# A change to a kernel

A Trainium2 kernel in Tile. Each change is traced through the code before it is run; then its result is given, and at the end why.

## The inputs

From the reference program:

~~~python
kernel_name = 'mk_decoder_postln_d2_seqx_r4_9e67c5'
~~~

The reference program's inputs, by name, type and shape:

~~~text
x: float32 [16, 128, 256]
ctx_1024: float32 [16, 128, 256]
fside_BxSxS2_0: float32 [16, 128, 128]
mask_SxS2_ik0: int32 [128, 128]
L0_attn_gate_norm_w: float32 [256]
L0_attn_gate_w: float32 [8, 256]
L0_attn_shared_gate_w: float32 [1024, 256]
L0_attn_shared_down_w: float32 [256, 512]
L0_attn_expert_gate_w: float32 [8, 1024, 256]
L0_attn_expert_down_w: float32 [8, 256, 512]
L0_xattn_Wq: float32 [256, 256]
L0_xattn_bq: float32 [256]
L0_xattn_Wk: float32 [256, 256]
L0_xattn_bk: float32 [256]
L0_xattn_Wv: float32 [256, 256]
L0_xattn_bv: float32 [256]
L0_xattn_Wo: float32 [256, 256]
L0_xattn_bo: float32 [256]
L0_xattn_distance_scaling: float32 []
L0_ffn_kernel: float32 [256, 256]
L0_ffn_bias: float32 [256]
L0_ffn_a: float32 [256, 16]
L0_ffn_b: float32 [16, 256]
L1_attn_norm_w: float32 [256]
L1_attn_in_proj_w: float32 [256, 1288]
L1_attn_conv_w: float32 [768, 4]
L1_attn_conv_b: float32 [768]
L1_attn_dt_bias: float32 [8]
L1_attn_A_log: float32 [8]
L1_attn_D: float32 [8]
L1_attn_ssm_norm_w: float32 [512]
L1_attn_out_proj_w: float32 [512, 256]
L1_attn_scorer_w1: float32 [256, 64]
L1_attn_scorer_w2: float32 [64, 1]
L1_attn_summ_w: float32 [256, 64]
L1_attn_q_w: float32 [256, 64]
L1_attn_k_w: float32 [64, 64]
L1_attn_v_w: float32 [64, 256]
L1_attn_gate_w: float32 [512, 256]
L1_xattn_W_q: float32 [256, 1024]
L1_xattn_W_k: float32 [256, 1024]
L1_xattn_W_v: float32 [256, 1024]
L1_xattn_W_o: float32 [1024, 256]
L1_ffn_gate_w: float32 [8, 256]
L1_ffn_w_gate: float32 [8, 1024, 256]
L1_ffn_w_up: float32 [8, 1024, 256]
L1_ffn_w_down: float32 [8, 256, 1024]
~~~

## The kernel

This version passes the check below. Parts that the changes do not touch are left out, as marked.

~~~python
from contextlib import ExitStack
from types import SimpleNamespace
import concourse.bass as bass
import concourse.tile as tile
from concourse import mybir
from concourse.masks import make_identity
F32 = mybir.dt.float32
F16 = mybir.dt.float16
BF16 = mybir.dt.bfloat16
I32 = mybir.dt.int32
U32 = mybir.dt.uint32
AF = mybir.ActivationFunctionType
ALU = mybir.AluOpType
AX = mybir.AxisListType
PSUM = bass.MemoryType.PSUM
DRAM = bass.MemoryType.DRAM
P = 128
NB = 16
D = 256
KD = D // P
MAGIC = 12582912.0
class Kernel:
    def __init__(self, tc, ins, ctx):
        self.tc, self.nc, self.ins = tc, tc.nc, ins
        nc = self.nc
        self.const = ctx.enter_context(tc.tile_pool(name="const", bufs=1))
# ... lines 27 to 31 left out
        self.ones = self.new(self.const, [P, P], F32, "ones")
# ... lines 33 to 43 left out
        self.mhalf = self.new(self.const, [P, 16], F32, "mhalf")
        nc.gpsimd.memset(self.mhalf, -0.5)
        self.iota = self.new(self.const, [P, 64], F32, "iota")
# ... lines 47 to 50 left out
    def new(self, pool, shape, dtype, tag, bufs=None):
        return pool.tile(shape, dtype, name=tag, tag=tag, bufs=bufs)
    def load(self, pool, name, shape, src=None, rearr=None, **kw):
        t = self.new(pool, shape, F32, name)
        src = self.ins[name] if src is None else src
        self.nc.sync.dma_start(t, src.rearrange(rearr, **kw) if rearr else src)
        return t
    def rows(self, pool, name, n):
        t = self.new(pool, [P, n], F32, name)
        self.nc.sync.dma_start(t, self.ins[name].partition_broadcast(P))
        return t
    def rsqrt(self, pool, out, sums, scale, eps, tag):
        n = out.shape[-1]
        t = self.new(pool, [P, n], F32, tag)[: out.shape[0]]
        self.nc.gpsimd.tensor_scalar(t, sums, scale, eps, ALU.mult, ALU.add)
        self.nc.gpsimd.tensor_tensor(out, t, self.mhalf[: out.shape[0], :n], ALU.pow)
    def layernorm(self, pool, out, r):
        nc = self.nc
        st = self.new(pool, [P, 6], F32, "ln_st")
        nc.vector.bn_stats(st, r)
        mv = self.new(pool, [P, 2], F32, "ln_mv")
        nc.vector.bn_aggr(mv, st)
        rs = self.new(pool, [P, 1], F32, "ln_rs")
        self.rsqrt(pool, rs, mv[:, 1:2], 1.0, 1e-5, "ln_t")
        nc.vector.tensor_scalar(out, r, mv[:, 0:1], rs, ALU.subtract, ALU.mult)
    def transposed(self, ps, dst, tiles, tag, scale=None):
        nc = self.nc
        for k in range(dst.shape[1]):
            pt = self.new(ps, [P, 512], F32, tag)
            for i, t in enumerate(tiles):
                nc.tensor.transpose(pt[:, i * P:(i + 1) * P], t[:, k * P:(k + 1) * P], self.ident)
            n = len(tiles) * P
            if scale is not None:
                nc.vector.tensor_scalar(dst[:, k, :], pt[:, :n], scale[:, k:k + 1], None, ALU.mult)
            else:
                nc.scalar.copy(dst[:, k, :], pt[:, :n])
NE = 8
CAP = 320
FF = 512
PAIR = 2 * CAP
NT = NE * CAP // P
QW = D // 2 + 4
def stage0(K, ahead):
    tc, nc = K.tc, K.nc
    x = K.x
    with ExitStack() as ctx:
        wp = ctx.enter_context(tc.tile_pool(name="s0_w", bufs=2))
        keep = ctx.enter_context(tc.tile_pool(name="s0_keep", bufs=1))
        work = ctx.enter_context(tc.tile_pool(name="s0_work", bufs=2))
        small = ctx.enter_context(tc.tile_pool(name="s0_small", bufs=4))
        dram = ctx.enter_context(tc.tile_pool(name="s0_dram", bufs=1, space=DRAM))
        ps = ctx.enter_context(tc.tile_pool(name="s0_ps", bufs=2, space=PSUM))
        for b in range(NB):
            nc.sync.dma_start(x[b], K.ins["x"][b])
        magic = K.new(keep, [P, 1], F32, "magic")
        nc.vector.memset(magic, MAGIC)
        parts = K.new(keep, [P, 2], F32, "parts")
        nc.vector.memset(parts[:, 0:1], 1.0 / (D * 2 * FF))
        nc.vector.memset(parts[:, 1:2], 1.0 / (D * FF))
        def weights(e):
            w = K.new(wp, [P, 3, 4 * D], F32, "w")
            nc.sync.dma_start(w[:, :2, :], K.ins["w_gate"][e].rearrange("(k p) n -> p k n", p=P))
            nc.sync.dma_start(
                w[:, 2, :].rearrange("p (k n) -> p k n", n=D), K.ins["w_down"][e].rearrange("(k p) n -> p k n", p=P),
            )
            wf = w.rearrange("p k n -> p (k n)")
            gate, down = slice(0, 2 * 4 * D), slice(2 * 4 * D, 3 * 4 * D)
            acc = K.new(small, [P, 2], F32, "w_acc")
            q = K.new(wp, [P, 3, 4 * D], BF16, "q", bufs=5)
            qf = q.rearrange("p k n -> p (k n)")
            nc.scalar.activation(qf[:, gate], wf[:, gate], AF.Abs, accum_out=acc[:, 0:1])
            nc.vector.tensor_reduce(acc[:, 1:2], wf[:, down], AX.X, ALU.add, apply_absolute_value=True)
            tot = K.new(ps, [P, 2], F32, "ps_o")
            nc.tensor.matmul(tot, K.ones, acc, start=True, stop=True)
            mean = K.new(small, [P, 2], F32, "w_mean")
            nc.vector.tensor_tensor(mean, tot, parts, ALU.mult)
            nc.vector.tensor_scalar(mean, mean, 1e-5, None, ALU.max)
            s = K.new(small, [P, 2], F32, "w_s")
            nc.vector.reciprocal(s, mean)
            back = K.new(small, [P, 2], F32, "w_back", bufs=10)
            nc.vector.tensor_scalar(back, mean, 1.0 / 127.0, None, ALU.mult)
            nc.scalar.activation(wf[:, gate], wf[:, gate], AF.Identity, scale=s[:, 0:1], bias=magic)
            nc.scalar.activation(wf[:, down], wf[:, down], AF.Identity, scale=s[:, 1:2], bias=magic)
            nc.vector.tensor_scalar(qf, wf, MAGIC, 1.0, ALU.subtract, ALU.min)
            nc.vector.tensor_scalar(qf, qf, -1.0, None, ALU.max)
            return q, q[:, 2, :].rearrange("p (k n) -> p k n", n=D), back
        ss = K.new(keep, [P, NB], F32, "ss")
# ... lines 138 to 142 left out
        shared = weights(NE)
# ... lines 144 to 153 left out
        xq = K.new(keep, [P, NB, QW], I32, "xq")
        nc.vector.memset(xq[:, :, D // 2:], 0)
        for b in range(NB):
            t = K.new(work, [P, FF], F32, "m_sg", bufs=3)[:, :D]
            nc.vector.tensor_scalar(t, x[b], rs_bit[:, b:b + 1], sc[:, b:b + 1], ALU.mult, ALU.mult)
            nc.vector.tensor_scalar(xq[:, b, :D // 2].bitcast(BF16), t, MAGIC, MAGIC, ALU.add, ALU.subtract)
        nc.vector.tensor_copy(xq[:, :, D // 2:D // 2 + 1].bitcast(F32), a.unsqueeze(2))
        gw = K.load(keep, "gate_wT", [P, KD, NE], rearr="(k p) e -> p k e", p=P)
        gn = K.load(keep, "gate_norm_w", [P, KD], rearr="(k p) -> p k", p=P)
        for k in range(KD):
            nc.vector.tensor_scalar(gw[:, k, :], gw[:, k, :], gn[:, k:k + 1], None, ALU.mult)
        lg_ps = K.new(ps, [P, NB, NE], F32, "ps_o")
        for b in range(NB):
            if b % 4 == 0:
                xT = K.new(work, [P, KD, 4 * P], F32, "xT")
                nc.scalar.dma_start(xT, K.ins["xT"].rearrange("(k p) n -> p k n", p=P)[:, :, b * P:(b + 4) * P])
            for k in range(KD):
                nc.tensor.matmul(
                    lg_ps[:, b, :], xT[:, k, b % 4 * P:(b % 4 + 1) * P], gw[:, k, :],
                    start=(k == 0), stop=(k == KD - 1),
                )
        W3 = [P, NB, NE]
        def over(v):
            return v.unsqueeze(2).to_broadcast(W3)
        pr = K.new(keep, W3, F32, "pr")
        nc.vector.tensor_tensor(pr, lg_ps, over(rs_gate), ALU.mult)
        softmax8(K, small, pr)
        W4 = [P, NB, NE, NE]
        before = K.new(keep, [P, NE, NE], F32, "before")
        nc.gpsimd.affine_select(
            out=before, in_=K.ones[:, :NE * NE].rearrange("p (e j) -> p e j", j=NE),
            compare_op=ALU.is_gt, fill=0.0, base=0, pattern=[[1, NE], [-1, NE]], channel_multiplier=0,
        )
        me, other = pr.unsqueeze(3).to_broadcast(W4), pr.unsqueeze(2).to_broadcast(W4)
        gt, eq = (
            K.new(work, [P, 5, FF], F32, "m_h")[:, :2, :].rearrange("p a (b e j) -> p (a b) e j", e=NE, j=NE)
            for _ in range(2)
        )
        nc.vector.tensor_tensor(gt, other, me, ALU.is_gt)
        nc.vector.tensor_tensor(eq, other, me, ALU.is_equal)
        nc.vector.tensor_tensor(eq, eq, before.unsqueeze(1).to_broadcast(W4), ALU.mult)
        nc.vector.tensor_tensor(gt, gt, eq, ALU.add)
        rank = K.new(keep, W3, F32, "rank")
        nc.vector.tensor_reduce(rank, gt, AX.X, ALU.add)
        sel = K.new(keep, W3, F32, "sel")
        nc.vector.tensor_scalar(sel, pr, 0.0, None, ALU.is_gt)
        top = K.new(keep, W3, F32, "top")
        nc.vector.tensor_scalar(top, rank, 2.0, None, ALU.is_lt)
        nc.vector.tensor_tensor(sel, sel, top, ALU.mult)
        first = K.new(keep, [P, NE, NB], F32, "first")
        nc.vector.memset(first, 1.0)
        nc.vector.memset(first[:, :, 0:1], 0.0)
        sel_e = sel.rearrange("p b e -> p e b")
        sofar = K.new(keep, [P, NE, NB], F32, "sofar")
        nc.vector.tensor_copy(sofar, sel_e)
        run = K.new(keep, [P, NE, NB], F32, "run")
        nc.vector.tensor_tensor_scan(
            run.rearrange("p e b -> p (e b)"), first.rearrange("p e b -> p (e b)"),
            sofar.rearrange("p e b -> p (e b)"), 0.0, ALU.mult, ALU.add,
        )
        nc.vector.tensor_tensor(run, run, sofar, ALU.subtract)
        cum = K.new(ps, [P, NE, NB], F32, "ps_o")
        nc.tensor.matmul(cum, K.upper, sofar, start=True, stop=False)
        nc.tensor.matmul(cum, K.ones, run, start=False, stop=True)
# ... lines 218 to 222 left out
        wk = K.new(keep, W3, F32, "wk")
        nc.vector.tensor_tensor(wk, pr, kept, ALU.mult)
        at = K.new(keep, [P, NE], F32, "at")
# ... lines 226 to 229 left out
        row = K.new(keep, W3, F32, "row")
# ... lines 231 to 235 left out
        y_dram = K.new(dram, [NE * CAP, D], F32, "y_dram")
        xq_dram = K.new(dram, [NB * P, QW], I32, "xq_dram")
        nc.sync.dma_start(xq_dram.rearrange("(b p) c -> p b c", p=P), xq)
        place = K.new(keep, [P, P], BF16, "place")
        nc.gpsimd.iota(
            place, pattern=[[1, P]], base=0, channel_multiplier=0, allow_small_or_imprecise_dtypes=True,
        )
        number = K.new(keep, [P, 2, NB], BF16, "number")
        nc.gpsimd.iota(
            number[:, 0, :], pattern=[[0, NB]], base=0, channel_multiplier=1, allow_small_or_imprecise_dtypes=True,
        )
        nc.gpsimd.iota(
            number[:, 1, :], pattern=[[P, NB]], base=0, channel_multiplier=0, allow_small_or_imprecise_dtypes=True,
        )
        who = K.new(ps, [P, 2, NT], F32, "ps_o")
        idx, wt = [], []
        for k in range(2):
            is_k = K.new(small, W3, F32, "is_k", bufs=2)
            nc.vector.tensor_scalar(is_k, rank, float(k), None, ALU.is_equal)
            t = K.new(small, W3, F32, "pick", bufs=2)
            nc.vector.tensor_tensor(t, is_k, row, ALU.mult)
            f = K.new(small, [P, NB], F32, "idx_f")
            nc.vector.tensor_reduce(f, t, AX.X, ALU.add)
            i = K.new(keep, [P, NB], U32, f"idx{k}")
            nc.vector.tensor_copy(i, f)
            t = K.new(small, W3, F32, "pick", bufs=2)
            nc.vector.tensor_tensor(t, is_k, wk, ALU.mult)
            w = K.new(keep, [P, NB], F32, f"wt{k}")
            nc.vector.tensor_reduce(w, t, AX.X, ALU.add)
            idx.append(i)
            wt.append(w)
            lost = K.new(small, [P, NB], F32, "lost")
            nc.vector.tensor_scalar(lost, w, 0.0, float(NT * P), ALU.is_equal, ALU.mult)
            nc.vector.tensor_tensor(lost, lost, f, ALU.add)
            i = K.new(small, [P, NB], I32, "row_i")
            nc.vector.tensor_copy(i, lost)
            j = K.new(small, [P, 2, NB], I32, "row_j")
            nc.vector.tensor_scalar(j[:, 0, :], i, P - 1, None, ALU.bitwise_and)
            nc.vector.tensor_scalar(j[:, 1, :], i, 7, None, ALU.logical_shift_right)
# ... lines 275 to 298 left out
        nc.vector.tensor_tensor(whose, whose, who[:, 1, :], ALU.add)
        token = K.new(keep, [P, NT], U32, "token")
        nc.vector.tensor_copy(token, whose)
        def mlp(tiles, rows, factor, bg, bd, done):
            T = len(tiles)
            xqT = K.new(work, [P, 10, P], BF16, "xqT")
            for t0 in range(0, T, 4):
                n = min(4, T - t0)
                pt = K.new(ps, [P, 8, P], BF16, "ps_t")
                for t in range(n):
                    for k in range(KD):
                        nc.tensor.transpose(pt[:, 2 * t + k, :], rows(t0 + t)[:, k * P:(k + 1) * P], K.identb)
                nc.scalar.copy(xqT[:, 2 * t0:2 * (t0 + n), :], pt[:, :2 * n, :])
            s1 = K.new(small, [P, T], F32, "m_s1")
            nc.vector.tensor_tensor(s1, factor, bg, ALU.mult)
            h = K.new(work, [P, 5, FF], F32, "m_h")
            ss = K.new(small, [P, 5], F32, "m_ss")
            am = K.new(small, [P, 5], F32, "m_am")
            for t in range(T):
                pg = K.new(ps, [P, FF], F32, "ps_g")
                py = K.new(ps, [P, FF], F32, "ps_y")
                for j, dst in enumerate((pg, py)):
                    for part, w in tiles[t]:
                        for k in range(KD):
                            nc.tensor.matmul(
                                dst[part, :], xqT[:, 2 * t + k, part], w[0][:, k, FF * j:FF * j + FF],
                                start=(k == 0), stop=(k == KD - 1),
                            )
                sg = K.new(work, [P, FF], F32, "m_sg", bufs=3)
                nc.scalar.activation(sg, pg, AF.Silu, scale=s1[:, t:t + 1])
                nc.vector.scalar_tensor_tensor(h[:, t, :], py, s1[:, t:t + 1], sg, ALU.mult, ALU.mult)
                nc.scalar.activation(sg, h[:, t, :], AF.Square, accum_out=ss[:, t:t + 1])
                nc.vector.tensor_reduce(am[:, t:t + 1], h[:, t, :], AX.X, ALU.max, apply_absolute_value=True)
            rs = K.new(small, [P, 5], F32, "m_rs")
            K.rsqrt(small, rs[:, :T], ss[:, :T], 1.0 / FF, 1e-8, "m_rt")
            a2 = K.new(small, [P, 5], F32, "m_a2")
            nc.vector.tensor_tensor(a2[:, :T], am[:, :T], rs[:, :T], ALU.mult)
            nc.vector.tensor_scalar(a2[:, :T], a2[:, :T], 1e-5, None, ALU.max)
            s2 = K.new(small, [P, 5], F32, "m_s2")
            nc.vector.reciprocal(s2[:, :T], a2[:, :T])
            nc.vector.scalar_tensor_tensor(s2[:, :T], rs[:, :T], 127.0, s2[:, :T], ALU.mult, ALU.mult)
            s3 = K.new(small, [P, 5], F32, "m_s3")
            nc.vector.tensor_tensor(s3[:, :T], a2[:, :T], bd, ALU.mult)
            for t in range(T):
                if t % 2:
                    nc.scalar.activation(h[:, t, :], h[:, t, :], AF.Identity, scale=s2[:, t:t + 1], bias=magic)
                else:
                    nc.vector.tensor_scalar(h[:, t, :], h[:, t, :], s2[:, t:t + 1], MAGIC, ALU.mult, ALU.add)
                pt = K.new(ps, [P, 4, P], F32, "ps_t")
                for k in range(4):
                    nc.tensor.transpose(pt[:, k, :], h[:, t, k * P:(k + 1) * P], K.ident)
                hT = K.new(work, [P, 4, P], BF16, "m_hT", bufs=3)
                if t % 2:
                    nc.vector.tensor_scalar(hT, pt, MAGIC, None, ALU.subtract)
                else:
                    nc.scalar.activation(hT, pt, AF.Identity, bias=unmagic)
                po = K.new(ps, [P, D], F32, "ps_o")
                for part, w in tiles[t]:
                    for k in range(4):
                        nc.tensor.matmul(po[part, :], hT[:, k, part], w[1][:, k, :], start=(k == 0), stop=(k == 3))
                done(t, po, s3[:, t:t + 1])
        unmagic = K.new(keep, [P, 1], F32, "unmagic")
        nc.vector.memset(unmagic, -MAGIC)
        every = slice(0, P)
        ahead()
        ready = {}
        def shared4(g):
            def add(t, po, s):
                b = 4 * g + t
                nc.vector.scalar_tensor_tensor(x[b], po, s, x[b], ALU.mult, ALU.add)
            ab = a[:, 4 * g:4 * g + 4]
            mlp(
                [[(every, shared)]] * 4, lambda t: xq[:, 4 * g + t, :D // 2].bitcast(BF16), ab,
                shared[2][:, 0:1].to_broadcast([P, 4]), shared[2][:, 1:2].to_broadcast([P, 4]), add,
            )
        def routed2(j):
            mine = slice(PAIR * j, PAIR * j + PAIR)
            xe = K.new(work, [P, 5, QW], I32, "xe", bufs=4)
            for t in range(5):
                nc.gpsimd.indirect_dma_start(
                    out=xe[:, t, :], out_offset=None, in_=xq_dram[:],
                    in_offset=bass.IndirectOffsetOnAxis(ap=token[:, 5 * j + t:5 * j + t + 1], axis=0),
                )
            w0, w1 = ready.pop(2 * j), ready.pop(2 * j + 1)
            backs = []
            for i in range(2):
                t = K.new(small, [P, 5], F32, f"m_b{i}")
                nc.vector.tensor_copy(t[:, 0:2], w0[2][:, i:i + 1].to_broadcast([P, 2]))
                nc.vector.tensor_copy(t[:, 2:4], w1[2][:, i:i + 1].to_broadcast([P, 2]))
                nc.vector.tensor_copy(t[:64, 4:5], w0[2][:64, i:i + 1])
                nc.vector.tensor_copy(t[64:, 4:5], w1[2][64:, i:i + 1])
                backs.append(t)
            y = K.new(work, [P, 5, D], F32, "y", bufs=3)
            def put(t, po, s):
                if t % 2:
                    nc.vector.tensor_scalar(y[:, t, :], po, s, None, ALU.mult)
                else:
                    nc.scalar.mul(y[:, t, :], po, s)
            mlp(
                [[(every, w0)]] * 2 + [[(every, w1)]] * 2 + [[(slice(0, 64), w0), (slice(64, P), w1)]],
                lambda t: xe[:, t, :D // 2].bitcast(BF16),
                xe[:, :, D // 2:D // 2 + 1].bitcast(F32).rearrange("p t c -> p (t c)"), *backs, put,
            )
            nc.sync.dma_start(y_dram[mine, :].rearrange("(t p) c -> p t c", p=P), y)
        for g in range(4):
            shared4(g)
            if g % 2:
                ready[g // 2] = weights(g // 2)
        for j in range(NE // 2):
            for e in (2 * j + 2, 2 * j + 3):
                if e < NE:
                    ready[e] = weights(e)
            routed2(j)
        for b in range(NB):
            if b % 2 == 0:
                g = K.new(work, [P, 5, D], F32, "y", bufs=3)
            for k in range(2):
                gk = g[:, 2 * (b % 2) + k, :]
                nc.gpsimd.indirect_dma_start(
                    out=gk, out_offset=None, in_=y_dram[:],
                    in_offset=bass.IndirectOffsetOnAxis(ap=idx[k][:, b:b + 1], axis=0),
                )
                nc.vector.scalar_tensor_tensor(x[b], gk, wt[k][:, b:b + 1], x[b], ALU.mult, ALU.add)
            K.layernorm(small, x[b], x[b])
def softmax8(K, small, pr):
    nc = K.nc
    m = K.new(small, [P, NB], F32, "sm_m")
    nc.vector.tensor_reduce(m, pr, AX.X, ALU.max)
    nc.vector.tensor_tensor(pr, pr, m.unsqueeze(2).to_broadcast([P, NB, NE]), ALU.subtract)
    nc.scalar.activation(pr, pr, AF.Exp)
    s = K.new(small, [P, NB], F32, "sm_s")
    nc.vector.tensor_reduce(s, pr, AX.X, ALU.add)
    nc.vector.reciprocal(s, s)
    nc.vector.tensor_tensor(pr, pr, s.unsqueeze(2).to_broadcast([P, NB, NE]), ALU.mult)
NH = 16
HD = 16
# ... lines 435 to 437 left out
        K.load(pool, n, [P, KD, D], rearr="(k p) n -> p k n", p=P)
# ... lines 439 to 441 left out
        K.load(pool, n, [P, KD], rearr="(k p) -> p k", p=P) for n in ("l0x_bq", "l0x_bk", "l0x_bv")
# ... lines 443 to 447 left out
def stage1(K, w, ctxT):
    tc, nc = K.tc, K.nc
    x = K.x
    with ExitStack() as ctx:
        keep = ctx.enter_context(tc.tile_pool(name="s1_keep", bufs=1))
        grp = ctx.enter_context(tc.tile_pool(name="s1_grp", bufs=2))
        work = ctx.enter_context(tc.tile_pool(name="s1_work", bufs=2))
        small = ctx.enter_context(tc.tile_pool(name="s1_small", bufs=4))
        ps = ctx.enter_context(tc.tile_pool(name="s1_ps", bufs=2, space=PSUM))
# ... lines 457 to 467 left out
        nc.gpsimd.iota(pi, pattern=[[0, 1]], base=0, channel_multiplier=1)
        nc.vector.tensor_scalar(pi, pi, 4, 1, ALU.logical_shift_right, ALU.bitwise_and)
        mine = K.new(keep, [P, 2], F32, "mine")
# ... lines 471 to 491 left out
        xT, qT, kT, s, oT = {}, {}, {}, {}, {}
        def turn(g):
            xT[g] = K.new(grp, [P, KD, 512], F32, "xT")
            K.transposed(ps, xT[g], x[4 * g:4 * g + 4], "ps_m")
        def queries(g):
            qT[g] = K.new(grp, [P, KD, 512], F32, "qT")
            for c in range(KD):
                pq = K.new(ps, [P, 512], F32, "ps_m")
                for k in range(KD):
                    nc.tensor.matmul(pq, w.q[:, k, c * P:(c + 1) * P], xT[g][:, k, :], start=(k == 0), stop=(k == 1))
                nc.scalar.activation(qT[g][:, c, :], pq, AF.Identity, scale=HD ** -0.5, bias=bq[:, c:c + 1])
        def keys(g, c):
            if c == 0:
                kT[g] = K.new(grp, [P, KD, 2, 512], F32, "kT")
            pk = K.new(ps, [P, 512], F32, "ps_m")
            for k in range(KD):
                nc.tensor.matmul(
                    pk, w.k[:, k, c * P:(c + 1) * P], ctxT[:, k, g * 512:g * 512 + 512], start=(k == 0), stop=(k == 1),
                )
            for j in range(2):
                nc.scalar.activation(
                    kT[g][:, c, j, :], pk, AF.Identity, scale=mine[:, j:j + 1], bias=bk[:, c, j:j + 1],
                )
        def values(b):
            pv = K.new(ps, [P, NH // 2, 2, HD], F32, "ps_m")
            for k in range(KD):
                nc.tensor.matmul(pv, ctxT[:, k, b * P:(b + 1) * P], w.v[:, k, :], start=(k == 0), stop=(k == 1))
            for j in range(2):
                nc.vector.tensor_copy(
                    vals[b % 3].rearrange("p (h i) j d -> p h i j d", i=2)[:, :, j, j, :], pv[:, :, j, :],
                )
        def weights(b):
            g, i = divmod(b, 4)
            at = slice(i * P, i * P + P)
            s[b] = K.new(work, [P, 4, 2, 2, P], F32, "s", bufs=3)
            pss = [K.new(ps, [P, 2, 2, 2, P], F32, "ps_s") for _ in range(2)]
            for c in range(KD):
                for r in range(4):
                    rows = slice(32 * r, 32 * r + 32)
                    nc.tensor.matmul(
                        pss[r // 2][:, r % 2, c, :, :], qT[g][rows, c, at], kT[g][rows, c, :, at],
                        start=True, stop=True,
                    )
            for h in range(2):
                half = s[b][:, 2 * h:2 * h + 2, :, :, :].rearrange("p r c j k -> p (r c j) k")
                nc.vector.tensor_tensor(
                    half, pss[h].rearrange("p r c j k -> p (r c j) k"),
                    bias[:, b, :].unsqueeze(1).to_broadcast([P, 8, P]), ALU.add,
                )
                m = K.new(small, [P, 8], F32, "m")
                nc.vector.tensor_reduce(m, half, AX.X, ALU.max, negate=True)
                for i in range(8):
                    nc.scalar.activation(half[:, i, :], half[:, i, :], AF.Exp, bias=m[:, i:i + 1])
        def turn_weights(b):
            for r in range(4):
                sr = s[b][:, r, :, :, :].rearrange("p c j k -> p (c j) k")
                pt = K.new(ps, [P, 4, P], F32, "ps_t", bufs=1)
                for i in range(4):
                    nc.tensor.transpose(pt[:, i, :], sr[:, i, :], K.ident)
                if r % 2:
                    nc.vector.tensor_copy(sr, pt)
                else:
                    nc.scalar.copy(sr, pt)
# ... lines 555 to 575 left out
        def finish(b):
            py = K.new(ps, [P, D], F32, "ps_m")
            for k in range(KD):
                nc.tensor.matmul(py, oT[b][:, k, :], w.o[:, k, :], start=(k == 0), stop=(k == 1))
            r = K.new(work, [P, D], F32, "r")
            nc.gpsimd.tensor_tensor(r, x[b], bo, ALU.add)
            nc.vector.tensor_tensor(r, r, py, ALU.add)
            K.layernorm(small, x[b], r)
# ... lines 584 to 609 left out
def load2(K, pool):
    w = SimpleNamespace()
    w.kernel = K.load(pool, "l0f_kernel", [P, KD, D], rearr="(k p) n -> p k n", p=P)
    w.aT = K.load(pool, "l0f_aT", [16, D])
    w.b = K.load(pool, "l0f_b", [16, D])
    w.bias = K.rows(pool, "l0f_bias", D)
    return w
def stage2(K, wts):
    tc, nc = K.tc, K.nc
    x = K.x
    with ExitStack() as ctx:
        work = ctx.enter_context(tc.tile_pool(name="s2_work", bufs=3))
        small = ctx.enter_context(tc.tile_pool(name="s2_small", bufs=4))
        ps = ctx.enter_context(tc.tile_pool(name="s2_ps", bufs=2, space=PSUM))
        w = wts.kernel
        am = K.new(small, [P, 1], F32, "am")
        nc.vector.tensor_reduce(am, w, AX.XY, ALU.max, apply_absolute_value=True)
        amT = K.new(ps, [1, P], F32, "ps_a")
        nc.tensor.transpose(amT, am, K.ident)
        top = K.new(small, [1, 1], F32, "top")
# ... lines 630 to 654 left out
SH = 8
SP = 64
DI = SH * SP
NST = 128
CONV = DI + 2 * NST
CG = CONV // P
TAPS = 4
SLOTS = 50
SUM = 64
# ... lines 664 to 680 left out
def stage3(K, w):
    tc, nc = K.tc, K.nc
    with ExitStack() as ctx:
        keep = ctx.enter_context(tc.tile_pool(name="s3_keep", bufs=1))
# ... lines 685 to 696 left out
def ssm(K, w, m):
    tc, nc = K.tc, K.nc
    x = K.x
    with ExitStack() as ctx:
        grp = ctx.enter_context(tc.tile_pool(name="s3_grp", bufs=2))
        work = ctx.enter_context(tc.tile_pool(name="s3_work", bufs=2))
        small = ctx.enter_context(tc.tile_pool(name="s3_small", bufs=2))
        ps = ctx.enter_context(tc.tile_pool(name="s3_ps", bufs=2, space=PSUM))
        ss = K.new(grp, [P, NB], F32, "ss", bufs=1)
# ... lines 706 to 708 left out
        rs = K.new(grp, [P, NB], F32, "rs", bufs=1)
        K.rsqrt(small, rs, ss, 1.0 / D, 1e-5, "rs_t")
        for g in range(4):
# ... lines 712 to 736 left out
            W = [P, 4, SH]
# ... lines 738 to 836 left out
def memory(K, w, m):
    tc, nc = K.tc, K.nc
    x = K.x
    with ExitStack() as ctx:
        one = ctx.enter_context(tc.tile_pool(name="s3m_one", bufs=1))
        work = ctx.enter_context(tc.tile_pool(name="s3m_work", bufs=2))
        small = ctx.enter_context(tc.tile_pool(name="s3m_small", bufs=4))
        dram = ctx.enter_context(tc.tile_pool(name="s3m_dram", bufs=1, space=DRAM))
        ps = ctx.enter_context(tc.tile_pool(name="s3m_ps", bufs=2, space=PSUM))
# ... lines 846 to 851 left out
        row = K.new(one, [P, NB, P], F32, "row")
# ... lines 853 to 856 left out
        rank = K.new(one, [P, NB], F32, "rank")
# ... lines 858 to 879 left out
        nc.tensor.matmul(ptot, K.ones, sums, start=True, stop=True)
# ... lines 881 to 884 left out
        some = K.new(small, [P, 1], F32, "some")
        nc.vector.tensor_scalar(some, count, 0.0, None, ALU.is_gt)
        nc.vector.tensor_tensor(cond, cond, some, ALU.mult)
        iota = K.iota[:, :SLOTS]
# ... lines 889 to 909 left out
        W = [P, NB, SLOTS]
# ... lines 911 to 958 left out
HK = 64
NC = NH * HK // P
def load4(K, pool):
    w = SimpleNamespace()
    w.q, w.k, w.v = (
        K.load(pool, n, [P, KD, NH * HK], rearr="(k p) n -> p k n", p=P)
        for n in ("l1x_W_q", "l1x_W_k", "l1x_W_v")
    )
    w.o = K.load(pool, "l1x_W_o", [P, NC, D], rearr="(k p) n -> p k n", p=P)
    w.mask = K.new(pool, [P, P], I32, "mask")
    K.nc.sync.dma_start(w.mask, K.ins["mask"])
    return w
def stage4(K, w, ctxT):
    tc, nc = K.tc, K.nc
    x = K.x
    with ExitStack() as ctx:
        keep = ctx.enter_context(tc.tile_pool(name="s4_keep", bufs=1))
        grp = ctx.enter_context(tc.tile_pool(name="s4_grp", bufs=2))
        work = ctx.enter_context(tc.tile_pool(name="s4_work", bufs=2))
        small = ctx.enter_context(tc.tile_pool(name="s4_small", bufs=4))
        ps = ctx.enter_context(tc.tile_pool(name="s4_ps", bufs=2, space=PSUM))
# ... lines 980 to 982 left out
        G = 2
        n = G * P
        xT, qT, kT, v, s, oT = {}, {}, {}, {}, {}, {}
        def turn(g):
            xT[g] = K.new(grp, [P, KD, n], F32, "xT")
            pt = K.new(ps, [P, KD, n], F32, "ps_m")
            for k in range(KD):
                for i in range(G):
                    nc.tensor.transpose(pt[:, k, i * P:(i + 1) * P], x[G * g + i][:, k * P:(k + 1) * P], K.ident)
            nc.scalar.copy(xT[g], pt)
        def project(dst, wt, src, scale):
            for c in range(0, NC, 2):
                pq = K.new(ps, [P, 2, n], F32, "ps_m")
                for j in range(2):
                    at = slice((c + j) * P, (c + j + 1) * P)
                    for k in range(KD):
                        nc.tensor.matmul(pq[:, j, :], wt[:, k, at], src[:, k, :], start=(k == 0), stop=(k == KD - 1))
                nc.vector.tensor_scalar(dst[:, c:c + 2, :], pq, scale, None, ALU.mult)
        def queries(g):
            qT[g] = K.new(grp, [P, NC, n], F32, "qT")
            project(qT[g], w.q, xT[g], HK ** -0.5)
        def keys(g):
            kT[g] = K.new(grp, [P, NC, n], F32, "kT")
            project(kT[g], w.k, ctxT[:, :, g * n:g * n + n], 1.0)
        def values(b):
            v[b] = K.new(work, [P, NH, HK], F32, "v", bufs=3)
            for j in range(2):
                pv = K.new(ps, [P, 512], F32, "ps_m")
                for k in range(KD):
                    nc.tensor.matmul(
                        pv, ctxT[:, k, b * P:(b + 1) * P], w.v[:, k, 512 * j:512 * j + 512],
                        start=(k == 0), stop=(k == KD - 1),
                    )
                nc.scalar.copy(v[b][:, 8 * j:8 * j + 8, :].rearrange("p h d -> p (h d)"), pv)
        def weights(b):
            g, at = divmod(b, G)
            mine = slice(at * P, at * P + P)
            s[b] = K.new(work, [P, NH, P], F32, "s")
            for j in range(2):
                half = s[b][:, 8 * j:8 * j + 8, :]
                pss = K.new(ps, [P, 2, 4, P], F32, "ps_s")
                for c in range(4):
                    for r in range(2):
                        rows = slice(64 * r, 64 * r + 64)
                        nc.tensor.matmul(
                            pss[:, r, c, :], qT[g][rows, 4 * j + c, mine], kT[g][rows, 4 * j + c, mine],
                            start=True, stop=True,
                        )
                nc.vector.tensor_tensor(
                    half, pss.rearrange("p r c k -> p (r c) k"), hide.unsqueeze(1).to_broadcast([P, 8, P]), ALU.add,
                )
                m = K.new(small, [P, 8], F32, "m")
                nc.vector.tensor_reduce(m, half, AX.X, ALU.max, negate=True)
                t = K.new(small, [P, 8], F32, "t")
                for i in range(8):
                    nc.scalar.activation(
                        half[:, i, :], half[:, i, :], AF.Exp, bias=m[:, i:i + 1], accum_out=t[:, i:i + 1],
                    )
                nc.vector.reciprocal(t, t)
                nc.gpsimd.tensor_tensor(half, half, t.unsqueeze(2).to_broadcast([P, 8, P]), ALU.mult)
        def turn_weights(b):
            for i in range(4):
                pt = K.new(ps, [P, 4, P], F32, "ps_t")
                for j in range(4):
                    nc.tensor.transpose(pt[:, j, :], s[b][:, 4 * i + j, :], K.ident)
                if i % 2:
                    nc.vector.tensor_copy(s[b][:, 4 * i:4 * i + 4, :], pt)
                else:
                    nc.scalar.copy(s[b][:, 4 * i:4 * i + 4, :], pt)
        def attend4(b):
            oT[b] = K.new(work, [P, NC, P], F32, "oT")
            for j in range(2):
                po = K.new(ps, [P, 4, P], F32, "ps_t")
                for c in range(4):
                    for r in range(2):
                        nc.tensor.matmul(
                            po[64 * r:64 * r + 64, c, :], v[b][:, 2 * (4 * j + c) + r, :], s[b][:, 8 * j + 4 * r + c, :],
                            start=True, stop=True,
                        )
                nc.scalar.copy(oT[b][:, 4 * j:4 * j + 4, :], po)
        def finish(b):
            py = K.new(ps, [P, D], F32, "ps_m")
            for c in range(NC):
                nc.tensor.matmul(py, oT[b][:, c, :], w.o[:, c, :], start=(c == 0), stop=(c == NC - 1))
            r = K.new(work, [P, D], F32, "r")
            nc.vector.tensor_tensor(r, x[b], py, ALU.add)
            K.layernorm(small, x[b], r)
        last = NB // G
# ... lines 1071 to 1097 left out
TOK = 32
FI = 1024
def load5(K, pool, e):
    w = SimpleNamespace()
    w.gate, w.up, w.down = (
        K.load(pool, n, [P, nk, m], src=K.ins[n][e], rearr="(k p) n -> p k n", p=P)
        for n, nk, m in (("l1f_gateT", KD, FI), ("l1f_upT", KD, FI), ("l1f_downT", FI // P, D))
    )
    return w
def stage5(K, wp, ready, out):
    tc, nc = K.tc, K.nc
    x = K.x
    with ExitStack() as ctx:
        keep = ctx.enter_context(tc.tile_pool(name="s5_keep", bufs=1))
        work = ctx.enter_context(tc.tile_pool(name="s5_work", bufs=2))
        small = ctx.enter_context(tc.tile_pool(name="s5_small", bufs=4))
        ps = ctx.enter_context(tc.tile_pool(name="s5_ps", bufs=2, space=PSUM))
        gw = K.load(keep, "l1f_gate_wT", [P, KD, NE], rearr="(k p) e -> p k e", p=P)
# ... lines 1116 to 1126 left out
        left = K.new(keep, [P, P], F32, "left")
        nc.vector.tensor_copy(left, pt)
        for _ in range(TOK // 8):
# ... lines 1130 to 1132 left out
        sel = K.new(keep, [P, P], F32, "sel")
# ... lines 1134 to 1142 left out
        W = [P, 4, NE, TOK]
# ... lines 1144 to 1210 left out
def decoder(tc, ins, out):
    with ExitStack() as ctx:
        K = Kernel(tc, ins, ctx)
        def pool(stack, name, **kw):
            return stack.enter_context(tc.tile_pool(name=name, **{"bufs": 1, **kw}))
        with ExitStack() as until4:
            shared = pool(until4, "w_ctx", side="right")
            w = SimpleNamespace()
            with ExitStack() as until2:
                p12 = pool(until2, "w_12")
                def ahead():
                    w.ctxT = K.load(shared, "ctxT", [P, KD, NB * P], rearr="(k p) n -> p k n", p=P)
                    w.one, w.two = load1(K, p12), load2(K, p12)
# ... lines 1224 to 1238 left out
    def T(a):
        return np.ascontiguousarray(np.swapaxes(a, -1, -2))
# ... lines 1241 to 1274 left out
def kernel(**inputs):
# ... lines 1276 to 1279 left out
    ins = {
        n[len("in_"):-len("_dram")]: nc.dram_tensor(n, v.shape, mybir.dt.from_np(v.dtype), kind="ExternalInput").ap()
        for n, v in arrays.items()
    }
    out = nc.dram_tensor("out_0_dram", (NB, P, D), F32, kind="ExternalOutput").ap()
# ... lines 1285 to 1289 left out
~~~

## The check

Each version is built for the chip and then run in the instruction-level simulator with its race detector on. The run must end, and the outputs must be finite and agree with the reference within bounds. A version can fail by a data race, a semaphore race, a deadlock, NaN or inf, wrong values, a read of memory that it has not written, or a refusal by the build. The simulator fills memory that was never written with NaN and refuses most reads of bytes that still belong to an earlier tile. Tile gives a tile its slot at its first write; tiles of one tag take their slots in the order in which the code first writes them, while other ready work may be reordered; a deadlock over slots is found when the kernel is built. The race detector takes semaphore waits and drains, with what follows from them, as order. Queue order serves between TensorE's matmuls and transposes, except in the row-tile case below; on another engine it does not order a compute instruction's write after an earlier compute instruction's read, whatever the distance. It also counts as data races, when nothing orders them, two engines on one PSUM bank and 32-partition quadrant, reads included; two matmuls from different row tiles of one tiling mode into one bank and quadrant; and two Pool instructions in which different Q7 cores both read or both write the same 16 partitions, the cores being counted from each operand's start partition. A wait on an engine's compute instruction covers its earlier compute instructions. Most reads of SBUF or PSUM bytes last written under another tensor's name are refused, padding included.

## Change 1, to the kernel above

~~~diff
--- before.py
+++ after.py
@@ -63,7 +63,7 @@
         n = out.shape[-1]
         t = self.new(pool, [P, n], F32, tag)[: out.shape[0]]
         self.nc.gpsimd.tensor_scalar(t, sums, scale, eps, ALU.mult, ALU.add)
-        self.nc.gpsimd.tensor_tensor(out, t, self.mhalf[: out.shape[0], :n], ALU.pow)
+        return self.nc.gpsimd.tensor_tensor(out, t, self.mhalf[: out.shape[0], :n], ALU.pow)
     def layernorm(self, pool, out, r):
         nc = self.nc
         st = self.new(pool, [P, 6], F32, "ln_st")
@@ -102,13 +102,18 @@
         ps = ctx.enter_context(tc.tile_pool(name="s0_ps", bufs=2, space=PSUM))
         for b in range(NB):
             nc.sync.dma_start(x[b], K.ins["x"][b])
+        xT = [K.new(work, [P, 5, FF], F32, "m_h")[:, :4, :].rearrange("p (k j) n -> p k (j n)", k=KD) for _ in range(2)]
+        for i in range(2):
+            nc.sync.dma_start(
+                xT[i], K.ins["xT"].rearrange("(k p) n -> p k n", p=P)[:, :, i * NB // 2 * P:(i + 1) * NB // 2 * P],
+            )
         magic = K.new(keep, [P, 1], F32, "magic")
         nc.vector.memset(magic, MAGIC)
         parts = K.new(keep, [P, 2], F32, "parts")
         nc.vector.memset(parts[:, 0:1], 1.0 / (D * 2 * FF))
         nc.vector.memset(parts[:, 1:2], 1.0 / (D * FF))
         def weights(e):
-            w = K.new(wp, [P, 3, 4 * D], F32, "w")
+            w = K.new(wp, [P, 3, 4 * D], F32, "w", bufs=3)
             nc.sync.dma_start(w[:, :2, :], K.ins["w_gate"][e].rearrange("(k p) n -> p k n", p=P))
             nc.sync.dma_start(
                 w[:, 2, :].rearrange("p (k n) -> p k n", n=D), K.ins["w_down"][e].rearrange("(k p) n -> p k n", p=P),
@@ -164,12 +169,10 @@
             nc.vector.tensor_scalar(gw[:, k, :], gw[:, k, :], gn[:, k:k + 1], None, ALU.mult)
         lg_ps = K.new(ps, [P, NB, NE], F32, "ps_o")
         for b in range(NB):
-            if b % 4 == 0:
-                xT = K.new(work, [P, KD, 4 * P], F32, "xT")
-                nc.scalar.dma_start(xT, K.ins["xT"].rearrange("(k p) n -> p k n", p=P)[:, :, b * P:(b + 4) * P])
+            i = b % (NB // 2)
             for k in range(KD):
                 nc.tensor.matmul(
-                    lg_ps[:, b, :], xT[:, k, b % 4 * P:(b % 4 + 1) * P], gw[:, k, :],
+                    lg_ps[:, b, :], xT[2 * b // NB][:, k, i * P:(i + 1) * P], gw[:, k, :],
                     start=(k == 0), stop=(k == KD - 1),
                 )
         W3 = [P, NB, NE]
@@ -178,28 +181,27 @@
         pr = K.new(keep, W3, F32, "pr")
         nc.vector.tensor_tensor(pr, lg_ps, over(rs_gate), ALU.mult)
         softmax8(K, small, pr)
-        W4 = [P, NB, NE, NE]
-        before = K.new(keep, [P, NE, NE], F32, "before")
-        nc.gpsimd.affine_select(
-            out=before, in_=K.ones[:, :NE * NE].rearrange("p (e j) -> p e j", j=NE),
-            compare_op=ALU.is_gt, fill=0.0, base=0, pattern=[[1, NE], [-1, NE]], channel_multiplier=0,
+        order = K.new(keep, [P, NE], F32, "order")
+        nc.gpsimd.iota(
+            order, pattern=[[-1, NE]], base=NE, channel_multiplier=0, allow_small_or_imprecise_dtypes=True,
         )
-        me, other = pr.unsqueeze(3).to_broadcast(W4), pr.unsqueeze(2).to_broadcast(W4)
-        gt, eq = (
-            K.new(work, [P, 5, FF], F32, "m_h")[:, :2, :].rearrange("p a (b e j) -> p (a b) e j", e=NE, j=NE)
-            for _ in range(2)
-        )
-        nc.vector.tensor_tensor(gt, other, me, ALU.is_gt)
-        nc.vector.tensor_tensor(eq, other, me, ALU.is_equal)
-        nc.vector.tensor_tensor(eq, eq, before.unsqueeze(1).to_broadcast(W4), ALU.mult)
-        nc.vector.tensor_tensor(gt, gt, eq, ALU.add)
-        rank = K.new(keep, W3, F32, "rank")
-        nc.vector.tensor_reduce(rank, gt, AX.X, ALU.add)
+        is_k = []
+        left = pr
+        for k in range(2):
+            best = K.new(small, [P, NB], F32, "best")
+            nc.vector.tensor_reduce(best, left, AX.X, ALU.max)
+            t = K.new(keep, W3, F32, f"is_{k}")
+            nc.vector.tensor_tensor(t, left, over(best), ALU.is_equal)
+            nc.vector.tensor_tensor(t, t, order.unsqueeze(1).to_broadcast(W3), ALU.mult)
+            nc.vector.tensor_reduce(best, t, AX.X, ALU.max)
+            nc.vector.tensor_tensor(t, t, over(best), ALU.is_equal)
+            is_k.append(t)
+            if k == 0:
+                left = K.new(keep, W3, F32, "left")
+                nc.vector.scalar_tensor_tensor(left, t, -2.0, pr, ALU.mult, ALU.add)
         sel = K.new(keep, W3, F32, "sel")
-        nc.vector.tensor_scalar(sel, pr, 0.0, None, ALU.is_gt)
-        top = K.new(keep, W3, F32, "top")
-        nc.vector.tensor_scalar(top, rank, 2.0, None, ALU.is_lt)
-        nc.vector.tensor_tensor(sel, sel, top, ALU.mult)
+        nc.vector.tensor_tensor(sel, is_k[0], is_k[1], ALU.add)
+        nc.vector.scalar_tensor_tensor(sel, pr, 0.0, sel, ALU.is_gt, ALU.mult)
         first = K.new(keep, [P, NE, NB], F32, "first")
         nc.vector.memset(first, 1.0)
         nc.vector.memset(first[:, :, 0:1], 0.0)
@@ -250,16 +252,14 @@
         who = K.new(ps, [P, 2, NT], F32, "ps_o")
         idx, wt = [], []
         for k in range(2):
-            is_k = K.new(small, W3, F32, "is_k", bufs=2)
-            nc.vector.tensor_scalar(is_k, rank, float(k), None, ALU.is_equal)
             t = K.new(small, W3, F32, "pick", bufs=2)
-            nc.vector.tensor_tensor(t, is_k, row, ALU.mult)
+            nc.vector.tensor_tensor(t, is_k[k], row, ALU.mult)
             f = K.new(small, [P, NB], F32, "idx_f")
             nc.vector.tensor_reduce(f, t, AX.X, ALU.add)
             i = K.new(keep, [P, NB], U32, f"idx{k}")
             nc.vector.tensor_copy(i, f)
             t = K.new(small, W3, F32, "pick", bufs=2)
-            nc.vector.tensor_tensor(t, is_k, wk, ALU.mult)
+            nc.vector.tensor_tensor(t, is_k[k], wk, ALU.mult)
             w = K.new(keep, [P, NB], F32, f"wt{k}")
             nc.vector.tensor_reduce(w, t, AX.X, ALU.add)
             idx.append(i)
@@ -299,7 +299,7 @@
         nc.vector.tensor_tensor(whose, whose, who[:, 1, :], ALU.add)
         token = K.new(keep, [P, NT], U32, "token")
         nc.vector.tensor_copy(token, whose)
-        def mlp(tiles, rows, factor, bg, bd, done):
+        def first(tiles, rows, factor, bg, bd):
             T = len(tiles)
             xqT = K.new(work, [P, 10, P], BF16, "xqT")
             for t0 in range(0, T, 4):
@@ -330,7 +330,7 @@
                 nc.scalar.activation(sg, h[:, t, :], AF.Square, accum_out=ss[:, t:t + 1])
                 nc.vector.tensor_reduce(am[:, t:t + 1], h[:, t, :], AX.X, ALU.max, apply_absolute_value=True)
             rs = K.new(small, [P, 5], F32, "m_rs")
-            K.rsqrt(small, rs[:, :T], ss[:, :T], 1.0 / FF, 1e-8, "m_rt")
+            last = K.rsqrt(small, rs[:, :T], ss[:, :T], 1.0 / FF, 1e-8, "m_rt")
             a2 = K.new(small, [P, 5], F32, "m_a2")
             nc.vector.tensor_tensor(a2[:, :T], am[:, :T], rs[:, :T], ALU.mult)
             nc.vector.tensor_scalar(a2[:, :T], a2[:, :T], 1e-5, None, ALU.max)
@@ -339,7 +339,10 @@
             nc.vector.scalar_tensor_tensor(s2[:, :T], rs[:, :T], 127.0, s2[:, :T], ALU.mult, ALU.mult)
             s3 = K.new(small, [P, 5], F32, "m_s3")
             nc.vector.tensor_tensor(s3[:, :T], a2[:, :T], bd, ALU.mult)
-            for t in range(T):
+            return tiles, h, s2, s3, last
+        def second(state, done):
+            tiles, h, s2, s3, _ = state
+            for t in range(len(tiles)):
                 if t % 2:
                     nc.scalar.activation(h[:, t, :], h[:, t, :], AF.Identity, scale=s2[:, t:t + 1], bias=magic)
                 else:
@@ -360,26 +363,26 @@
         unmagic = K.new(keep, [P, 1], F32, "unmagic")
         nc.vector.memset(unmagic, -MAGIC)
         every = slice(0, P)
-        ahead()
-        ready = {}
         def shared4(g):
+            return first(
+                [[(every, shared)]] * 4, lambda t: xq[:, 4 * g + t, :D // 2].bitcast(BF16), a[:, 4 * g:4 * g + 4],
+                shared[2][:, 0:1].to_broadcast([P, 4]), shared[2][:, 1:2].to_broadcast([P, 4]),
+            )
+        def add4(g, state):
             def add(t, po, s):
                 b = 4 * g + t
                 nc.vector.scalar_tensor_tensor(x[b], po, s, x[b], ALU.mult, ALU.add)
-            ab = a[:, 4 * g:4 * g + 4]
-            mlp(
-                [[(every, shared)]] * 4, lambda t: xq[:, 4 * g + t, :D // 2].bitcast(BF16), ab,
-                shared[2][:, 0:1].to_broadcast([P, 4]), shared[2][:, 1:2].to_broadcast([P, 4]), add,
-            )
-        def routed2(j):
-            mine = slice(PAIR * j, PAIR * j + PAIR)
-            xe = K.new(work, [P, 5, QW], I32, "xe", bufs=4)
-            for t in range(5):
-                nc.gpsimd.indirect_dma_start(
-                    out=xe[:, t, :], out_offset=None, in_=xq_dram[:],
-                    in_offset=bass.IndirectOffsetOnAxis(ap=token[:, 5 * j + t:5 * j + t + 1], axis=0),
-                )
-            w0, w1 = ready.pop(2 * j), ready.pop(2 * j + 1)
+            second(state, add)
+        def fetch(j, after):
+            xe = K.new(work, [P, 5, QW], I32, "xe", bufs=2)
+            with tc.issue_after(after.ins):
+                for t in range(5):
+                    nc.gpsimd.indirect_dma_start(
+                        out=xe[:, t, :], out_offset=None, in_=xq_dram[:],
+                        in_offset=bass.IndirectOffsetOnAxis(ap=token[:, 5 * j + t:5 * j + t + 1], axis=0),
+                    )
+            return xe
+        def routed2(xe, w0, w1):
             backs = []
             for i in range(2):
                 t = K.new(small, [P, 5], F32, f"m_b{i}")
@@ -388,38 +391,65 @@
                 nc.vector.tensor_copy(t[:64, 4:5], w0[2][:64, i:i + 1])
                 nc.vector.tensor_copy(t[64:, 4:5], w1[2][64:, i:i + 1])
                 backs.append(t)
+            return first(
+                [[(every, w0)]] * 2 + [[(every, w1)]] * 2 + [[(slice(0, 64), w0), (slice(64, P), w1)]],
+                lambda t: xe[:, t, :D // 2].bitcast(BF16),
+                xe[:, :, D // 2:D // 2 + 1].bitcast(F32).rearrange("p t c -> p (t c)"), *backs,
+            )
+        def put2(j, state):
             y = K.new(work, [P, 5, D], F32, "y", bufs=3)
             def put(t, po, s):
                 if t % 2:
                     nc.vector.tensor_scalar(y[:, t, :], po, s, None, ALU.mult)
                 else:
                     nc.scalar.mul(y[:, t, :], po, s)
-            mlp(
-                [[(every, w0)]] * 2 + [[(every, w1)]] * 2 + [[(slice(0, 64), w0), (slice(64, P), w1)]],
-                lambda t: xe[:, t, :D // 2].bitcast(BF16),
-                xe[:, :, D // 2:D // 2 + 1].bitcast(F32).rearrange("p t c -> p (t c)"), *backs, put,
-            )
-            nc.sync.dma_start(y_dram[mine, :].rearrange("(t p) c -> p t c", p=P), y)
-        for g in range(4):
-            shared4(g)
-            if g % 2:
-                ready[g // 2] = weights(g // 2)
-        for j in range(NE // 2):
-            for e in (2 * j + 2, 2 * j + 3):
-                if e < NE:
-                    ready[e] = weights(e)
-            routed2(j)
-        for b in range(NB):
-            if b % 2 == 0:
-                g = K.new(work, [P, 5, D], F32, "y", bufs=3)
-            for k in range(2):
-                gk = g[:, 2 * (b % 2) + k, :]
-                nc.gpsimd.indirect_dma_start(
-                    out=gk, out_offset=None, in_=y_dram[:],
-                    in_offset=bass.IndirectOffsetOnAxis(ap=idx[k][:, b:b + 1], axis=0),
-                )
-                nc.vector.scalar_tensor_tensor(x[b], gk, wt[k][:, b:b + 1], x[b], ALU.mult, ALU.add)
-            K.layernorm(small, x[b], x[b])
+            second(state, put)
+            nc.sync.dma_start(y_dram[PAIR * j:PAIR * j + PAIR, :].rearrange("(t p) c -> p t c", p=P), y)
+        ws, xe = {}, {}
+        before = None
+        for i in range(4 + NE // 2):
+            if i < 4:
+                state = shared4(i)
+            else:
+                j = i - 4
+                state = routed2(xe.pop(j), ws[2 * j], ws[2 * j + 1])
+            if i == 0:
+                ws[0] = weights(0)
+            elif i == 1:
+                ws[1] = weights(1)
+                ahead()
+            elif 2 <= i < 5:
+                for e in (2 * i - 2, 2 * i - 1):
+                    ws[e] = weights(e)
+            if 2 <= i < 6:
+                xe[i - 2] = fetch(i - 2, state[4])
+            if i > 0:
+                (add4 if i <= 4 else put2)(*before)
+            before = (i, state) if i < 4 else (i - 4, state)
+        put2(*before)
+        after = None
+        for b0 in range(0, NB, 4):
+            st = K.new(small, [P, 4, 6], F32, "ln_st4")
+            mv = K.new(small, [P, 4, 2], F32, "ln_mv4")
+            for i in range(4):
+                b = b0 + i
+                if i % 2 == 0:
+                    g = K.new(work, [P, 5, D], F32, "y", bufs=3)
+                for k in range(2):
+                    gk = g[:, 2 * (i % 2) + k, :]
+                    with tc.issue_after(after.ins) if after is not None and i >= 2 else ExitStack():
+                        nc.gpsimd.indirect_dma_start(
+                            out=gk, out_offset=None, in_=y_dram[:],
+                            in_offset=bass.IndirectOffsetOnAxis(ap=idx[k][:, b:b + 1], axis=0),
+                        )
+                    nc.vector.scalar_tensor_tensor(x[b], gk, wt[k][:, b:b + 1], x[b], ALU.mult, ALU.add)
+                nc.vector.bn_stats(st[:, i, :], x[b])
+                nc.vector.bn_aggr(mv[:, i, :], st[:, i, :])
+            rs = K.new(small, [P, 4], F32, "ln_rs4")
+            after = K.rsqrt(small, rs, mv[:, :, 1:2].rearrange("p b c -> p (b c)"), 1.0, 1e-5, "ln_t4")
+            for i in range(4):
+                b = b0 + i
+                nc.vector.tensor_scalar(x[b], x[b], mv[:, i, 0:1], rs[:, i:i + 1], ALU.subtract, ALU.mult)
 def softmax8(K, small, pr):
     nc = K.nc
     m = K.new(small, [P, NB], F32, "sm_m")
~~~

### Trace

1. The hunks in order.
 - `rsqrt` returns its last Pool instruction. No buffer changes.
 - `xT` becomes two views of tag `m_h` (work, 2 slots), loaded on the sync queue at the start. Tag `w` goes from 2 to 3 slots.
 - The logits matmuls read `xT[2 * b // NB]`. Tag `xT` in s0_work goes away.
 - The rank computation becomes two rounds of maximum. It adds `order`, `is_0`, `is_1`, `left` (keep) and `best` (small). It removes `before`, `rank`, `top` and the two `m_h` tiles `gt` and `eq`.
 - The pick loop reads `is_k[k]`, and tag `is_k` goes.
 - `mlp` splits into `first` and `second`, with `h`, `s2`, `s3` and the rsqrt instruction passed between them.
 - `shared4`, `add4`, `fetch`, `routed2` and `put2` are new forms. Tag `xe` goes from 4 to 2 slots, and `issue_after` is added.
 - The driver loop is pipelined over i = 0..7. `weights(e)` is called earlier. Tag `q` keeps `bufs=5`.
 - The final layernorm is batched by four, with tags `ln_st4`, `ln_mv4`, `ln_rs4` and `ln_t4`.

2. Space. `w` is 3*1024*4 = 12288 B per partition, so one more slot adds 12288. `xT` was 2*512*4 = 4096 B in two slots, so 8192 go. `xe` is 5*132*4 = 2640 B, and two fewer slots save 5280. The keep and small changes are a few hundred bytes each way: three new tiles of 512 plus `order`, against two of 512, `before` at 256 and two `is_k` slots of 512. The sum does not grow noticeably, so no space fault arises here.

3. `xT` in `m_h`. `[:, :4, :]` covers 4*512 = 2048 floats, seen as k = 2 by 1024 columns. The DMA source for i = 0 is columns 0..1023: `i * NB // 2 * P` is 0 and `(i + 1) * NB // 2 * P` is 1024. For i = 1 it is 1024..2047. The readers: b = 0 uses tile 0 at 0; b = 7 uses `14 // 16` = 0 at 896; b = 8 uses tile 1 at 0; b = 15 uses tile 1 at 896. All bytes read are written by that DMA under that name. The last reads are the logits matmuls, before the first `h`. Both slots then come free, which closes it.

4. Selection. Is a tie handled? `t` is 1 at maxima, times `order` = 8-e. The largest product is the lowest index, and the second `is_equal` leaves a one-hot value. For round 1, `left = -2*t + pr` drops the winner to at most -1, while the others are at least 0. A softmax value of 0 is still above it. `sel` is the union gated by `pr > 0`. `is_gt` then `mult` in `scalar_tensor_tensor` gives (pr > 0)*sel. The values match the old rank 0 and rank 1. `order` is written by Pool iota into SBUF in full before its read. Closed.

5. The name `first` is a tile earlier and a function later. The scan and memset that use the tile come before `def first`, so the rebinding is harmless. `before` in the driver likewise replaces nothing still used.

6. `m_h` in the pipeline. i = 0 writes h0. i = 1 writes h1, then second(0) reads h0. i = 2 writes h2 into h0's slot, which needs second(0), earlier in the code. Two slots suffice. `m_s2` and `m_s3` have 4 slots, and two are live.

7. `xe` in 2 slots. fetch(0) comes at i = 2 and fetch(1) at i = 3. fetch(2) at i = 4 follows `routed2(xe.pop(0), ...)` at i = 4, whose readers are all in `first`. Two slots suffice. The `issue_after` edges point to the rsqrt of the same trip, which precedes the fetch and does not depend on it.

8. Tag `q`, 5 slots, by trip. `shared = weights(NE)` takes one. i = 0: ws[0]. i = 1: ws[1]. i = 2: e = 2 and 3. All five are then taken: shared, 0, 1, 2, 3. i = 3: e = `2 * i - 2` = 4 and 5. Which slot can q(4) take?

9. Last readers. `shared` is read through `w[1]` in `second`, and the last such call is add4(3), made when i = 4 (`if i > 0: (add4 if i <= 4 else put2)(*before)`). ws[0] and ws[1] are first read by routed2 at i = 4 and last by put2(0) at i = 5. ws[2] and ws[3] are read later still. So at i = 3 no q slot is free, and the earliest release follows the matmuls of add4(3). In the old order weights(4) came after all four shared groups and routed2(0), which had released three slots.

10. Lateness alone might only be a stall, since other ready work can move ahead. Does anything tie add4(3) behind weights(4)? In `weights`, the first write of q(4) is `nc.scalar.activation(qf[:, gate], wf[:, gate], AF.Abs, accum_out=acc[:, 0:1])`. The same instruction writes acc column 0. Then `tot = K.new(ps, [P, 2], F32, "ps_o")` is written by `nc.tensor.matmul(tot, K.ones, acc, ...)`, which reads both columns of acc. So tot(4) cannot be written until q(4) has a slot.

11. Tag `ps_o` also serves `po = K.new(ps, [P, D], F32, "ps_o")` in `second`. Code order at i = 3 is: first(3), weights(4) with tot(4), weights(5) with tot(5), fetch(1), add4(2) with four `po` tiles. At i = 4 come routed2(0), weights(6) and weights(7), then add4(3) with its `po` tiles. Tiles of one tag get their first write in code order, so every `po` of add4(2) and add4(3) comes after tot(4).

12. The cycle: q(4) needs the release of shared, or of another of the five. The release of shared needs the matmuls into add4(3)'s `po`. Those `po` tiles need tot(4) written first. tot(4) needs acc(4), written by the instruction that waits for q(4)'s slot. The alternative through ws[0] needs put2(0), whose `po` tiles are later still. No path avoids it.

13. Could the count be off by one? At i = 2, q(3) is the fifth tile and fits. If `shared` were released early, q(4) would fit, but states 2 and 3 both carry `(every, shared)` in `tiles`, and `second` reads `w[1]`. The count stands. Tag `w` (3 slots) and `w_back` (10 slots for 9 tiles) do not add to it.

14. The batched layernorm: `mv[:, :, 1:2].rearrange(...)` is a step-2 view of four values. `bn_aggr` writes both columns for each i before rsqrt. `mhalf[:, :4]` is within 16. `after` is None only in the first group, and the conditional covers it. The gathers of y wait on releases by earlier code. No fault shows here.

15. The omitted lines 138 to 153 and 275 to 298 contain no redefinition that is visible here. The verdict rests on the printed `bufs=5`, the driver loop and tag `ps_o`. The only fault found is the slot cycle of step 12. It holds on every schedule, and the build finds it before any data moves. The forecast is a deadlock over slots.

Verdict before the run: it deadlocks (chance of passing: 6 in 100).

### Result

The version deadlocked.

~~~text
DeadlockException: Deadlock detected!
Tile q_1018 (needed by I-1019, InstActivation from kernel.py::126) is waiting for a slot of tag 'q' (without tag= or offset=, a tile's tag is its name) of pool 's0_w' (bufs=5); all of that tag's slots are held by q_193, q_564, q_656, q_834, q_854.
Tile w_1247 (needed by I-1248, InstDMACopy from kernel.py::117) is waiting for a slot of tag 'w' (without tag= or offset=, a tile's tag is its name) of pool 's0_w' (bufs=3); all of that tag's slots are held by w_1014, w_1034, w_1227.
Tile m_hT_1118 (needed by I-1119, InstTensorScalarPtr from kernel.py::355) is waiting for a slot of tag 'm_hT' (without tag= or offset=, a tile's tag is its name) of pool 's0_work' (bufs=3); all of that tag's slots are held by m_hT_1076, m_hT_1090, m_hT_1104.
Tile ps_t_1298 (needed by I-1299, InstMatmult from kernel.py::352) is waiting for a slot of tag 'ps_t' (without tag= or offset=, a tile's tag is its name) of pool 's0_ps' (bufs=2); all of that tag's slots are held by ps_t_1113, ps_t_1284.
If the tiles on a line above must be live at the same time, raise bufs= for their tag or give some of them another tag.
  line 1315, in kernel: with tile.TileContext(nc) as tc:
~~~

## Trying a fix

Steps 8 to 12 found this: q_1018 is q(4), and the five holders q_193 to q_854 are shared and experts 0 to 3. Line 355's m_hT_1118 stalls in add4(2) behind tot(4). Each remaining `weights` call must follow the `second` that frees its slot.

~~~diff
--- before.py
+++ after.py
@@ -419,6 +419,6 @@
                 ws[1] = weights(1)
                 ahead()
-            elif 2 <= i < 5:
-                for e in (2 * i - 2, 2 * i - 1):
+            elif i == 2:
+                for e in (2, 3):
                     ws[e] = weights(e)
             if 2 <= i < 6:
@@ -426,4 +426,6 @@
             if i > 0:
                 (add4 if i <= 4 else put2)(*before)
+            for e in {4: (4,), 5: (5, 6), 6: (7,)}.get(i, ()):
+                ws[e] = weights(e)
             before = (i, state) if i < 4 else (i - 4, state)
         put2(*before)
~~~

After add4(3), expert 4 replaces shared; after put2(0), experts 5 and 6 replace 0 and 1; after put2(1), expert 7 has room. At most five q tiles are live, and each pair exists before its routed2 call. No space is added. The build stopped before simulation, so a race or wrong value elsewhere in the change could still show, though the trace gives no sign of one. Chance of passing: 87 in 100.

The patched version passed the check.

The run confirms that the reordered calls cure the deadlock with five `q` slots, and shows no second fault; it was not on a chip. "Each remaining `weights` call must follow" is too strong, since more slots would also let calls come earlier. Given up is part of the change's lead: experts 4 and 5 move from i = 3 to 4 and 5, and 6 and 7 from 4 to 5 and 6.

## Why change 1 failed

The rule comes from the stated check: tiles of one tag are first written in code order. A producer that waits for a slot therefore also holds back, in any other tag where a tile's first write depends on it, every later tile.

The original kernel made only two `q` tiles (shared and expert 0) before its shared groups ended. Experts 1 to 3 came after them and before `routed2(0)`, so five slots sufficed.

On a chip. The build stops while the instructions are being ordered, so no program exists and nothing reaches a chip.

The trace in hindsight. Steps 8 to 12 decided it: the count of live `q` tiles at i = 3, `acc` tied to `q(4)`, and `tot(4)` ahead of every later `po`.

Step 2 is false in "a few hundred bytes each way". Before padding, the selection alone adds 1568 B in keep (three of 512, `order` 32) and removes 1280 B there, plus 1024 B for `is_k`. Its conclusion of no growth stands, since 12288 - 8192 - 5280 is -1184.

Step 15 counts line 143, which is printed, among the omitted lines 138 to 153. It had to leave the others open; the message bears its verdict out. The patched version keeps the new selection, the `m_h` loads, `fetch` and the batched layernorm, so its pass supports what steps 3, 4, 7 and 14 conclude, for this check.

To carry over. When a producer call moves earlier, in a pipelined loop or elsewhere, count the live tiles of its tag at that point against `bufs`. Then check whether a tile that the releasing consumers need waits on the blocked producer, directly or because an earlier tile of its tag, in PSUM or SBUF, does.
